# A change to a kernel

A Trainium2 kernel in Tile for eight cores. Each change is traced through the code before it is run; then its result is given, and at the end why.

## The inputs

From the reference program:

~~~python
kernel_name = 'mk_flamingo_gated_d1_seqx_r4_2f8323'
~~~

The reference program's inputs, by name, type and shape, before any split over the cores:

~~~text
x: bfloat16 [16, 128, 1024]
ctx_4096: bfloat16 [16, 128, 1024]
g_xattn: bfloat16 [1]
g_ffn: bfloat16 [1]
L0_xattn_Wq: bfloat16 [1024, 1024]
L0_xattn_bq: bfloat16 [1024]
L0_xattn_Wk: bfloat16 [1024, 1024]
L0_xattn_bk: bfloat16 [1024]
L0_ffn_A_w: bfloat16 [512, 1024]
L0_ffn_B_w: bfloat16 [1024, 512]
L0_ffn_Wq_w: bfloat16 [16, 1024]
L0_ffn_keys: bfloat16 [64, 16]
~~~

## The kernel

This version passes the check below.

~~~python
import concourse.bass as bass
from concourse import mybir
from concourse.libnrt import (
    PhysicalAddress,
    get_dma_mask_from_physical,
    logical_to_physical_core_id,
)
from concourse.masks import make_identity
BF = mybir.dt.bfloat16
F32 = mybir.dt.float32
AF = mybir.ActivationFunctionType
OP = mybir.AluOpType
AX = mybir.AxisListType
EPS = 1e-5
NEG = -3.0e38
ALL8 = ("core_a", "core_b", "hbm")
def input_shard_spec():
    return {
        "x": (ALL8, None, None),
        "ctx_4096": (ALL8, None, None),
        "L0_xattn_Wq": (None, ("core_a", "core_b")),
        "L0_xattn_Wk": (None, "hbm"),
        "L0_ffn_A_w": (ALL8, None),
        "L0_ffn_B_w": (ALL8, None),
    }
def _to_rank0(arm):
    rank = arm.logical % 8
    me = int(arm) % 128
    dst = logical_to_physical_core_id(arm.logical - rank, arm.node_id_4, trn_type="TRN2")
    pa = PhysicalAddress.from_phys(dst)
    return rank, pa, get_dma_mask_from_physical(me, dst)
def kernel(tc, ins, outs):
    nc = tc.nc
    x, ctx = ins["x"], ins["ctx_4096"]
    Wq, Wk = ins["L0_xattn_Wq"], ins["L0_xattn_Wk"]
    bq = ins["L0_xattn_bq"]
    A, B = ins["L0_ffn_A_w"], ins["L0_ffn_B_w"]
    Wr, keys = ins["L0_ffn_Wq_w"], ins["L0_ffn_keys"]
    gx, gf = ins["g_xattn"], ins["g_ffn"]
    out = outs[0]
    GROUPS = [list(range(8))]
    PIECES = ((0, 0, 512), (0, 512, 512), (1, 0, 256), (1, 512, 512), (1, 256, 256))
    HEAD = ((1, 2, 1), (2, 5, 2), (5, 7, 1), (3, 4, 1), (7, 8, 1))
    PART = ((1, 3, 1), (4, 7, 1), (3, 8, 4))
    TAIL = ((1, 2, 1), (2, 5, 2), (5, 7, 1), (3, 8, 4))
    RUNS = [[range(*g) for g in gs] for gs in (HEAD, HEAD, PART, TAIL, PART)]
    with (
        tc.sbuf_pool(name="main", bufs=1) as sb,
        tc.sbuf_pool(name="work", bufs=2) as wk,
        tc.psum_pool(name="ps", bufs=1) as ps,
        tc.psum_pool(name="acc", bufs=1) as pacc,
    ):
        m_cols = (128, 128, 256)
        mall = [sb.tile([128, 8, 2 * n + n // 128], BF, name=f"mall{j}") for j, n in enumerate(m_cols)]
        wall_a = sb.tile([128, 8, 512], BF, name="wall_a")
        wall_b = sb.tile([128, 8, 512], BF, name="wall_b")
        gat = [
            [sb.tile([128, len(g), PIECES[p][2]], BF, name=f"gat{p}_{g[0]}") for g in RUNS[p]] for p in range(5)
        ]
        wq_sb = sb.tile([128, 8, 256], BF, name="wq_sb")
        wk_sb = [sb.tile([128, 8, 256], BF, name=f"wk_sb{c}") for c in range(2)]
        bq_sb = sb.tile([128, 8], BF, name="bq_sb")
        xs = [sb.tile([128, 1024], BF, name=f"xs{b}") for b in range(2)]
        cs = [sb.tile([128, 1024], BF, name=f"cs{b}") for b in range(2)]
        a_sb = sb.tile([64, 1024], BF, name="a_sb")
        b_sb = sb.tile([128, 512], BF, name="b_sb")
        wr_sb = sb.tile([16, 1024], BF, name="wr_sb")
        key_sb = sb.tile([128, 128], BF, name="key_sb")
        g_sb = sb.tile([128, 2], BF, name="g_sb")
        ac = sb.tile([128, 1024], BF, name="ac")
        wrc = sb.tile([128, 1024], BF, name="wrc")
        warm = sb.tile([128, 512], BF, name="warm")
        for t in (warm, key_sb, ac, wrc):
            nc.vector.memset(t[:], 0.0)
        wq_v = Wq.rearrange("(p k) c -> p k c", k=8)
        wk_v = Wk.rearrange("(p k) c -> p k c", k=8)
        k_lo, k_hi = slice(0, 4), slice(4, 8)
        nc.sync.dma_start(wk_sb[0][:, k_lo, :], wk_v[:, k_lo, 0:256])
        nc.scalar.dma_start(wq_sb[:, k_lo, :], wq_v[:, k_lo, :])
        nc.sync.dma_start(wk_sb[0][:, k_hi, :], wk_v[:, k_hi, 0:256])
        nc.scalar.dma_start(wq_sb[:, k_hi, :], wq_v[:, k_hi, :])
        nc.scalar.dma_start(bq_sb[:], bq.rearrange("(p k) -> p k", k=8))
        nc.sync.dma_start(xs[0][:], x[0])
        nc.sync.dma_start(wk_sb[1][:, k_lo, :], wk_v[:, k_lo, 256:512])
        nc.sync.dma_start(wk_sb[1][:, k_hi, :], wk_v[:, k_hi, 256:512])
        nc.sync.dma_start(xs[1][:], x[1])
        nc.scalar.preload_act_table_set("natural_log_exp_and_others")
        nc.sync.dma_start(wr_sb[:], Wr[:, :])
        nc.sync.dma_start(key_sb[0:64, 0:16], keys[:, :])
        nc.sync.dma_start(g_sb[:, 0:1], gx[:].partition_broadcast(128))
        nc.sync.dma_start(g_sb[:, 1:2], gf[:].partition_broadcast(128))
        eps_t = sb.tile([128, 1], F32, name="eps_t")
        nc.vector.memset(eps_t[:], EPS)
        ident = sb.tile([128, 128], BF, name="ident")
        make_identity(nc, ident[:])
        turn, held = [0], set()
        def next_bank():
            while True:
                turn[0] = (turn[0] + 1) % 4
                if turn[0] not in held:
                    return f"bank{turn[0]}"
        x2p = [[pacc.tile([128, 512], F32, name=f"x2_{b}{h}") for h in range(2)] for b in range(2)]
        with tc.collective(
            replica_groups=GROUPS,
            shared_outs=[t[:] for t in (*mall, wall_a, wall_b, *(t for g in gat for t in g))],
            sems=5 + sum(len(runs) for runs in RUNS),
        ) as cc:
            s_m, s_wa, s_wb = cc.sems[0:3], cc.sems[3], cc.sems[4]
            s_g, at = [], 5
            for runs in RUNS:
                s_g.append(cc.sems[at : at + len(runs)])
                at += len(runs)
            def clear_banks():
                for i in range(7):
                    b, h = divmod(i % 4, 2)
                    nc.tensor.matmul(x2p[b][h][:], warm[:, 0:128], warm[:], start=True, stop=True)
            def keep_warm(n):
                pw = ps.tile([128, 512], F32, name="pw", tag=next_bank())
                for _ in range(n):
                    nc.tensor.matmul(pw[:], warm[:, 0:128], warm[:], start=True, stop=True)
            def m_acc(c, i):
                return x2p[0][0][:, i * 256 : (i + 1) * 256] if c == 0 else x2p[1][i][:, 0:256]
            def m_mm(c, k0, k1):
                for k in range(k0, k1):
                    for i in range(2):
                        nc.tensor.matmul(
                            m_acc(c, i), wq_sb[:, k, i * 128 : (i + 1) * 128], wk_sb[c][:, k, :],
                            start=False, stop=(k == 7), skip_group_check=True,
                        )
            def m_send(j, between=()):
                c, n = (0, 128) if j < 2 else (1, 256)
                c0 = 128 * j if j < 2 else 0
                mine = sb.tile([128, 2 * n + n // 128], BF, name=f"mine{j}")
                if c == 0:
                    nc.scalar.copy(
                        mine[:, 0:256].rearrange("p (i n) -> p i n", i=2),
                        x2p[0][0][:].rearrange("p (i n) -> p i n", i=2)[:, :, c0 : c0 + 128],
                    )
                else:
                    for i in range(2):
                        nc.scalar.copy(mine[:, i * 256 : (i + 1) * 256], m_acc(c, i))
                for f in between:
                    f()
                pu = ps.tile([128, 2], F32, name=f"pu{j}", tag=next_bank())
                for y in range(n // 128):
                    for k in range(8):
                        nc.tensor.matmul(
                            pu[:, y : y + 1], wk_sb[c][:, k, c0 + y * 128 : c0 + (y + 1) * 128], bq_sb[:, k : k + 1],
                            start=(k == 0), stop=(k == 7),
                        )
                nc.scalar.mul(mine[:, 2 * n : 2 * n + n // 128], pu[:, 0 : n // 128], 1.0 / 32)
                inc = cc.remote_dma_broadcast_einops(mall[j][:], mine[:], remote_sem=s_m[j], repeat="R p f -> S p R f")
                cc.wait_inc(s_m[j], inc, acquire=[mall[j][:]])
            xnT = sb.tile([128, 8, 2, 128], BF, name="xnT")
            rstd1 = [sb.tile([128, 1], F32, name=f"rstd1_{b}") for b in range(2)]
            h1 = [sb.tile([128, 1], F32, name=f"hl_{b}") for b in range(2)]
            st1 = [sb.tile([128, 2, 6], F32, name=f"st{b}") for b in range(2)]
            mv1 = [sb.tile([128, 2], F32, name=f"mv{b}") for b in range(2)]
            xn = [sb.tile([128, 1024], BF, name=f"xn{b}") for b in range(2)]
            def ln1_stats(b, h):
                nc.vector.bn_stats(st1[b][:, h, :], xs[b][:, h * 512 : (h + 1) * 512])
            def ln1_rstd(b):
                nc.vector.bn_aggr(mv1[b][:], st1[b][:].rearrange("p a b -> p (a b)"))
                ln = wk.tile([128, 1], F32, name="ln")
                nc.scalar.activation(ln[:], mv1[b][:, 1:2], AF.Ln, bias=eps_t[:])
                nc.scalar.activation(rstd1[b][:], ln[:], AF.Exp, scale=-0.5)
                nc.scalar.mul(h1[b][:], ln[:], 0.5)
            def ln1_xn(b):
                nc.vector.tensor_scalar(xn[b][:], xs[b][:], mv1[b][:, 0:1], rstd1[b][:], OP.subtract, OP.mult)
            def xn_trans(b):
                px = [ps.tile([128, 4, 128], BF, name=f"px{j}", tag=next_bank()) for j in range(2)]
                for k in range(8):
                    nc.tensor.transpose(px[k // 4][:, k % 4, :], xn[b][:, k * 128 : (k + 1) * 128], ident[:])
                nc.vector.tensor_copy(xnT[:, 0:4, b, :], px[0][:])
                (nc.vector.tensor_copy if b else nc.scalar.copy)(xnT[:, 4:8, b, :], px[1][:])
            wm_a = sb.tile([128, 512], BF, name="wm_a")
            wm_b = sb.tile([128, 512], BF, name="wm_b")
            asum = sb.tile([64, 1], F32, name="asum")
            def a_sum():
                nc.scalar.activation(ac[0:64, :], a_sb[:], AF.Identity, accum_out=asum[:])
            def a_center():
                nc.vector.tensor_scalar(asum[:], asum[:], 1.0 / 1024, None, OP.mult)
                nc.vector.tensor_scalar(ac[0:64, :], a_sb[:], asum[:], None, OP.subtract)
            def a_share():
                pa = ps.tile([128, 8, 64], F32, name="pa", tag=next_bank())
                for k in range(8):
                    nc.tensor.matmul(pa[:, k, :], ac[:, k * 128 : (k + 1) * 128], ident[:, 0:64], start=True, stop=True)
                nc.vector.tensor_copy(wm_a[:], pa[:].rearrange("p k n -> p (k n)"))
                inc = cc.remote_dma_broadcast_einops(wall_a[:], wm_a[:], remote_sem=s_wa, repeat="R p f -> S p R f")
                cc.wait_inc(s_wa, inc, acquire=[wall_a[:]])
            def b_share():
                pb = ps.tile([128, 4, 128], BF, name="pb", tag=next_bank())
                for k in range(4):
                    nc.tensor.transpose(pb[:, k, :], b_sb[:, k * 128 : (k + 1) * 128], ident[:])
                nc.scalar.mul(wm_b[:], pb[:].rearrange("p k n -> p (k n)"), tg[:, 1:2])
            def b_send():
                inc = cc.remote_dma_broadcast_einops(wall_b[:], wm_b[:], remote_sem=s_wb, repeat="R p f -> S p R f")
                cc.wait_inc(s_wb, inc, acquire=[wall_b[:]])
            gT = sb.tile([128, 8, 256], BF, name="gT")
            uf = [sb.tile([128, 2, n // 128], F32, name=f"uf{j}") for j, n in enumerate(m_cols)]
            flip = [0]
            T = [dict(), dict()]
            def g_tile(h, yy, b, act=None, bank=None, k0=0, k1=8):
                j, y2 = (yy, 0) if yy < 2 else (2, yy - 2)
                fresh = bank is not None
                if fresh:
                    c0 = 256 + h * 128
                    pg = x2p[1][bank][:, c0 : c0 + 128]
                elif k0:
                    pg = T[b]["pg", h, yy]
                else:
                    pg = ps.tile([128, 128], F32, name="pg", tag=next_bank())[:]
                T[b]["pg", h, yy] = pg
                for k in range(k0, k1):
                    ab, i = divmod(k, 2)
                    c0 = i * m_cols[j] + y2 * 128
                    nc.tensor.matmul(
                        pg, mall[j][:, ab * 2 + h, c0 : c0 + 128], xnT[:, k, b, :],
                        start=(k == 0 and not fresh), stop=(k == 7), skip_group_check=fresh,
                    )
                if k1 < 8:
                    return
                dst = gT[:, h * 4 + yy, b * 128 : (b + 1) * 128]
                flip[0] ^= 1
                if act is not None:
                    flip[0] = act
                if flip[0]:
                    nc.scalar.activation(dst, pg, AF.Identity, bias=uf[j][:, h, y2 : y2 + 1], scale=1.0 / 32)
                else:
                    nc.vector.tensor_scalar(dst, pg, 1.0 / 32, uf[j][:, h, y2 : y2 + 1], OP.mult, OP.add)
            cT = sb.tile([128, 8, 2, 128], BF, name="cT")
            def c_trans(b, j):
                pc = ps.tile([128, 4, 128], BF, name=f"pc{j}", tag=next_bank())
                for k in range(4):
                    c0 = (4 * j + k) * 128
                    nc.tensor.transpose(pc[:, k, :], cs[b][:, c0 : c0 + 128], ident[:])
                T[b]["pc"] = pc
                if not (b and j):
                    c_evac(b, j)
            def c_evac(b, j):
                (nc.scalar.copy if j else nc.vector.tensor_copy)(cT[:, 4 * j : 4 * j + 4, b, :], T[b]["pc"][:])
            tg = sb.tile([128, 2], F32, name="tg")
            tgr = [sb.tile([128, 1], F32, name=f"tgr{b}") for b in range(2)]
            def gates():
                neg1 = sb.tile([128, 2], F32, name="neg1")
                nc.gpsimd.memset(neg1[:], -1.0)
                nc.gpsimd.tensor_scalar(tg[:], g_sb[:], 40.0, None, OP.min)
                nc.scalar.activation(tg[:], tg[:], AF.Exp, scale=2.0)
                nc.gpsimd.tensor_scalar(tg[:], tg[:], 1.0, None, OP.add)
                nc.gpsimd.tensor_tensor(tg[:], tg[:], neg1[:], OP.pow)
                nc.gpsimd.tensor_scalar(tg[:], tg[:], -2.0, 1.0, OP.mult, OP.add)
                for b in range(2):
                    nc.gpsimd.tensor_scalar(tgr[b][:], tg[:, 0:1], rstd1[b][:], None, OP.mult)
                nc.gpsimd.tensor_scalar(tg[:, 1:2], tg[:, 1:2], 2.0, None, OP.mult)
            rsum = sb.tile([16, 1], F32, name="rsum")
            keyT = sb.tile([128, 64], BF, name="keyT")
            wrT = sb.tile([128, 8, 64], BF, name="wrT")
            def router_sum():
                nc.scalar.activation(wrc[0:16, :], wr_sb[:], AF.Identity, accum_out=rsum[:])
            def router_weights():
                nc.gpsimd.tensor_scalar(rsum[:], rsum[:], 1.0 / 1024, None, OP.mult)
                nc.gpsimd.tensor_scalar(wrc[0:16, :], wr_sb[:], rsum[:], None, OP.subtract)
            def router_keys_mm():
                T[0]["pk"] = pk = ps.tile([128, 64], F32, name="pk", tag=next_bank())
                nc.tensor.matmul(pk[:], key_sb[:], ident[:, 0:64], start=True, stop=True)
            def router_keys():
                nc.vector.tensor_copy(keyT[:], T[0]["pk"][:])
            def router_weights_mm():
                pr = ps.tile([128, 8, 64], F32, name="pr", tag=next_bank())
                for k in range(8):
                    nc.tensor.matmul(pr[:, k, :], wrc[:, k * 128 : (k + 1) * 128], keyT[:], start=True, stop=True)
                nc.scalar.copy(wrT[:], pr[:])
            def scores(b):
                d = T[b]
                d["pS"] = pS = ps.tile([128, 128], F32, name="pS", tag=next_bank())
                for k in range(8):
                    nc.tensor.matmul(
                        pS[:], gT[:, k, b * 128 : (b + 1) * 128], cT[:, k, b, :], start=(k == 0), stop=(k == 7)
                    )
            def row_max(b):
                T[b]["nmx"] = nmx = wk.tile([128, 1], F32, name="nmx")
                nc.vector.reduce_max(nmx[:], T[b]["pS"][:], axis=AX.X, negate=True)
            def softmax(b):
                d = T[b]
                nmx = d["nmx"]
                P = wk.tile([128, 128], BF, name="P")
                rs = wk.tile([128, 1], F32, name="rs")
                nc.scalar.activation(P[:], d["pS"][:], AF.Exp, bias=nmx[:], accum_out=rs[:])
                ri = wk.tile([128, 1], F32, name="ri")
                nc.vector.reciprocal(ri[:], rs[:])
                d["Pn"] = Pn = [wk.tile([128, 128], BF, name=f"Pn{j}") for j in range(2)]
                for j in (1, 0):
                    nc.vector.tensor_scalar(Pn[j][:], P[:], ri[:], tg[:, 0:1] if j else tgr[b][:], OP.mult, OP.mult)
            def x_part(b, h, eng):
                copy = nc.scalar.copy if eng == "act" else nc.vector.tensor_copy
                copy(x2p[b][h][:], xs[b][:, h * 512 : (h + 1) * 512])
            def p_trans(b, j):
                d = T[b]
                PT = d.setdefault("PT", [None, None])
                PT[j] = wk.tile([128, 128], BF, name=f"PT{j}")
                pT = ps.tile([128, 128], BF, name="pT", tag=next_bank())
                nc.tensor.transpose(pT[:], d["Pn"][j][:], ident[:])
                nc.vector.tensor_copy(PT[j][:], pT[:])
            def y_acc(b, h):
                acc = x2p[1][h] if not b else (x2p[0][0] if h else T[0]["pz"])
                return acc[:].rearrange("p (k t) -> p k t", k=4)
            def xn_part(b, h):
                nc.scalar.copy(y_acc(b, h), xnT[:, h * 4 : h * 4 + 4, b, :])
            def y_mm(b, h):
                d = T[b]
                if not h:
                    d["yT"] = wk.tile([128, 8, 128], BF, name="yT")
                pt = y_acc(b, h)
                for k in range(4):
                    c0 = (h * 4 + k) * 128
                    nc.tensor.matmul(
                        pt[:, k, :], cs[b][:, c0 : c0 + 128], d["PT"][0][:],
                        start=False, stop=True, skip_group_check=True,
                    )
                nc.scalar.copy(d["yT"][:, h * 4 : h * 4 + 4, :], pt)
            def x2_mm(b):
                for h in range(2):
                    nc.tensor.matmul(
                        x2p[b][h][:], T[b]["PT"][1][:], cs[b][:, h * 512 : (h + 1) * 512],
                        start=False, stop=True, skip_group_check=True,
                    )
            def stats2(b):
                d = T[b]
                st2 = wk.tile([128, 2, 6], F32, name="st2")
                for h in range(2):
                    nc.vector.bn_stats(st2[:, h, :], x2p[b][h][:])
                mv2 = wk.tile([128, 2], F32, name="mv2")
                ln2 = wk.tile([128, 1], F32, name="ln2")
                d["f"] = f = wk.tile([128, 1], F32, name="f")
                nc.vector.bn_aggr(mv2[:], st2[:].rearrange("p a b -> p (a b)"))
                nc.scalar.activation(ln2[:], mv2[:, 1:2], AF.Ln, bias=eps_t[:])
                nc.scalar.activation(f[:], ln2[:], AF.Exp, scale=-0.5, bias=h1[b][:])
            def ctx_router():
                pC = ps.tile([128, 64], F32, name="pC", tag=next_bank())
                for k in range(8):
                    nc.tensor.matmul(pC[:], cT[:, k, 1, :], wrT[:, k, :], start=(k == 0), stop=(k == 7))
                T[1]["cr"] = cr = sb.tile([128, 64], BF, name="cr")
                nc.scalar.copy(cr[:], pC[:])
            def x_router():
                T[1]["pR"] = pR = ps.tile([128, 64], F32, name="pR", tag=next_bank())[:]
                for k in range(8):
                    nc.tensor.matmul(
                        pR, xnT[:, k, 1, :], wrT[:, k, :], start=(k == 0), stop=False
                    )
            def p_router():
                nc.tensor.matmul(
                    T[1]["pR"], T[1]["PT"][0][:], T[1]["cr"][:], start=False, stop=True
                )
            def router_mm(b):
                d = T[b]
                pR = ps.tile([128, 64], F32, name="pR", tag=next_bank())[:]
                d["pR"] = pR
                for k in range(8):
                    nc.tensor.matmul(pR, d["yT"][:, k, :], wrT[:, k, :], start=(k == 0), stop=(k == 7))
            def top16(b):
                d = T[b]
                pR = d["pR"]
                m8 = wk.tile([128, 2, 8], F32, name="m8")
                r2 = wk.tile([128, 64], F32, name="r2")
                d["r3"] = r3 = wk.tile([128, 64], F32, name="r3")
                d["rm"] = rm = wk.tile([128, 64], F32, name="rm")
                nc.vector.max(m8[:, 0, :], pR)
                nc.vector.match_replace(r2[:], m8[:, 0, :], pR, NEG)
                nc.vector.tensor_scalar(rm[:], pR, m8[:, 0, 0:1], None, OP.subtract)
                nc.vector.max(m8[:, 1, :], r2[:])
                nc.vector.match_replace(r3[:], m8[:, 1, :], r2[:], NEG)
            def zmm(b, j):
                d = T[b]
                if b:
                    d[f"pz{j}"] = ps.tile([128, 256], F32, name=f"pz{j}", tag=next_bank())[:]
                else:
                    if not j:
                        d["pz"] = ps.tile([128, 512], F32, name="pz", tag=next_bank())
                        held.add(turn[0])
                    d[f"pz{j}"] = d["pz"][:, j * 256 : (j + 1) * 256]
                for k in range(8):
                    nc.tensor.matmul(
                        d[f"pz{j}"], d["yT"][:, k, :], wall_a[:, 4 * j : 4 * j + 4, k * 64 : (k + 1) * 64],
                        start=(k == 0 and (b > 0 or j == 0)), stop=(k == 7), skip_group_check=not b,
                    )
            def gate_exp(b):
                d = T[b]
                d["e"] = e = wk.tile([128, 64], F32, name="e")
                nc.scalar.activation(e[:], d["rm"][:], AF.Exp, scale=d["f"][:])
            def gate(b):
                d = T[b]
                ge = wk.tile([128, 64], F32, name="ge")
                gs = wk.tile([128, 1], F32, name="gs")
                nc.vector.scalar_tensor_tensor(ge[:], d["r3"][:], -1.0e38, d["e"][:], OP.is_lt, OP.mult, accum_out=gs[:])
                gi = wk.tile([128, 1], F32, name="gi")
                nc.vector.reciprocal(gi[:], gs[:])
                nc.vector.tensor_scalar(ge[:], ge[:], d["f"][:], None, OP.mult)
                d["zg"] = zg = [wk.tile([128, 32, 8], BF, name=f"zg{j}") for j in range(2)]
                d["gi"], d["ge"] = gi, ge
            def gate_z(b, j):
                d = T[b]
                nc.vector.scalar_tensor_tensor(
                    d["zg"][j][:], d[f"pz{j}"].rearrange("p (e r) -> p e r", r=8), d["gi"][:],
                    d["ge"][:, 32 * j : 32 * j + 32].unsqueeze(2).to_broadcast([128, 32, 8]), OP.mult, OP.mult,
                )
            def gate_trans(b, j):
                d = T[b]
                d[f"zT{j}"] = zT = wk.tile([128, 2, 128], BF, name=f"zT{j}")
                pq = ps.tile([128, 2, 128], BF, name="pq", tag=next_bank())
                zf = d["zg"][j][:].rearrange("p e r -> p (e r)")
                for k in range(2):
                    nc.tensor.transpose(pq[:, k, :], zf[:, k * 128 : (k + 1) * 128], ident[:])
                (nc.vector.tensor_copy if j else nc.scalar.copy)(zT[:], pq[:])
            def out_mm(b, c0, n, k0=0, k1=4):
                for k in range(k0, k1):
                    nc.tensor.matmul(
                        x2p[b][c0 // 512][:, c0 % 512 : c0 % 512 + n], T[b][f"zT{k // 2}"][:, k % 2, :],
                        wall_b[:, c0 // 128 : (c0 + n) // 128, k * 128 : (k + 1) * 128],
                        start=False, stop=(k == 3), skip_group_check=True,
                    )
            res = [sb.tile([128, 1024], BF, name=f"res{b}") for b in range(2)]
            def send(p, eng):
                b, c0, n = PIECES[p]
                r = res[b][:, c0 : c0 + n]
                copy = nc.scalar.copy if eng == "act" else nc.vector.tensor_copy
                copy(r, x2p[b][c0 // 512][:, c0 % 512 : c0 % 512 + n])
                for arm in tc.SwitchCoreId([mybir.EngineType.Pool]):
                    rank, pa_, mask = _to_rank0(arm)
                    if rank:
                        g = next(i for i, run in enumerate(RUNS[p]) if rank in run)
                        cc.remote_dma(
                            gat[p][g][:, RUNS[p][g].index(rank), :], r, remote_sem=s_g[p][g],
                            pid=pa_.pnc, routing_id=pa_.rid, dma_engine_mask=mask,
                        )
                    else:
                        for run, sem, t in zip(RUNS[p], s_g[p], gat[p]):
                            total = 0
                            for q in run:
                                src = logical_to_physical_core_id(arm.logical + q, arm.node_id_4, trn_type="TRN2")
                                total += bin(get_dma_mask_from_physical(src, int(arm) % 128)).count("1")
                            cc.wait_inc(sem, total, acquire=[t[:]])
            ov = out.rearrange("(r b) t d -> b t r d", b=2)
            def store_own(b, c0, n):
                (nc.scalar if b else nc.sync).dma_start(out[b][:, c0 : c0 + n], res[b][:, c0 : c0 + n])
            def store(p):
                b, c0, n = PIECES[p]
                for run, t in zip(RUNS[p], gat[p]):
                    nc.sync.dma_start(
                        ov[b, :, run[0] : run[-1] + 1 : run.step, c0 : c0 + n], t[:],
                        cond=(pid == 0), bounds_check="skip_entire_dma",
                    )
            L0 = ((0, 0), (1, 0), (0, 1), (1, 1))
            L1 = ((0, 2), (1, 2), (0, 3), (1, 3))
            with tc.manual_schedule():
                clear_banks()
                m_mm(0, 0, 8)
                ln1_stats(0, 0)
                ln1_stats(0, 1)
                m_send(0)
                m_send(1)
                nc.gpsimd.memset(a_sb[0:1, 0:1], 0.0)
                nc.sync.dma_start(a_sb[:], A[:, :])
                pid = nc.sync.partition_id()
                ln1_rstd(0)
                m_mm(1, 0, 8)
                ln1_xn(0)
                ln1_stats(1, 0)
                m_send(2, [lambda: xn_trans(0)])
                for b in range(2):
                    nc.gpsimd.memset(cs[b][0:1, 0:1], 0.0)
                    nc.sync.dma_start(cs[b][:], ctx[b])
                nc.gpsimd.memset(b_sb[0:1, 0:1], 0.0)
                nc.sync.dma_start(b_sb[:], B[:, :])
                nc.vector.tensor_copy(uf[0][:], mall[0][:, 0:2, 256:257])
                ln1_stats(1, 1)
                ln1_rstd(1)
                g_tile(*L0[0], 0, 0, None, 0, 4)
                g_tile(*L0[1], 0, 1, None, 0, 4)
                g_tile(*L0[0], 0, 0, None, 4, 8)
                nc.vector.tensor_copy(uf[1][:], mall[1][:, 0:2, 256:257])
                ln1_xn(1)
                g_tile(*L0[1], 0, 1, None, 4, 8)
                a_sum()
                g_tile(*L0[2], 0, 0)
                g_tile(*L0[3], 0, 1, None, 0, 4)
                xn_trans(1)
                g_tile(*L0[3], 0, 1, None, 4, 8)
                router_keys_mm()
                router_keys()
                a_center()
                gates()
                g_tile(*L0[0], 1, 0, 0)
                router_sum()
                xn_part(0, 0)
                router_weights()
                g_tile(*L0[1], 1, 0, 1)
                a_share()
                nc.vector.tensor_copy(uf[2][:], mall[2][:, 0:2, 512:514])
                x_part(0, 0, "dve")
                g_tile(*L1[0], 0, 0)
                xn_part(0, 1)
                g_tile(*L1[1], 0, 1)
                g_tile(*L1[2], 0, 1)
                g_tile(*L1[3], 0, 0)
                c_trans(0, 0)
                x_part(0, 1, "dve")
                c_trans(0, 1)
                b_share()
                b_send()
                g_tile(*L0[2], 1, 0, None, 0, 4)
                scores(0)
                row_max(0)
                g_tile(*L0[2], 1, 0, None, 4, 8)
                softmax(0)
                g_tile(*L0[3], 1, 1)
                router_weights_mm()
                g_tile(*L1[0], 1, 1)
                p_trans(0, 1)
                p_trans(0, 0)
                c_trans(1, 0)
                x2_mm(0)
                y_mm(0, 0)
                y_mm(0, 1)
                stats2(0)
                g_tile(*L1[1], 1, 0)
                c_trans(1, 1)
                router_mm(0)
                top16(0)
                nc.vector.memset(x2p[1][1][:, 384:512], 0.0)
                zmm(0, 0)
                zmm(0, 1)
                gate_exp(0)
                c_evac(1, 1)
                x_part(1, 0, "act")
                gate(0)
                gate_z(0, 0)
                gate_z(0, 1)
                g_tile(*L1[2], 1, 1)
                g_tile(*L1[3], 1, 1, 1)
                gate_trans(0, 0)
                gate_trans(0, 1)
                x_part(1, 1, "act")
                scores(1)
                row_max(1)
                softmax(1)
                xn_part(1, 0)
                out_mm(0, 0, 512)
                send(0, "act")
                store_own(0, 0, 512)
                store(0)
                ctx_router()
                xn_part(1, 1)
                p_trans(1, 1)
                out_mm(0, 512, 512, 0, 1)
                p_trans(1, 0)
                out_mm(0, 512, 512, 1, 2)
                x2_mm(1)
                y_mm(1, 0)
                held.clear()
                y_mm(1, 1)
                x_router()
                p_router()
                stats2(1)
                out_mm(0, 512, 512, 2, 4)
                zmm(1, 0)
                top16(1)
                gate_exp(1)
                send(1, "act")
                store_own(0, 512, 512)
                store(1)
                gate(1)
                gate_z(1, 0)
                zmm(1, 1)
                gate_trans(1, 0)
                gate_z(1, 1)
                gate_trans(1, 1)
                out_mm(1, 0, 256)
                send(2, "act")
                store_own(1, 0, 256)
                out_mm(1, 512, 512)
                send(3, "act")
                store_own(1, 512, 512)
                out_mm(1, 256, 256)
                send(4, "dve")
                store_own(1, 256, 256)
                store(2)
                store(3)
                store(4)
~~~

## The check

Each version is built for the chip and then run in the instruction-level simulator with its race detector on. The run must end, and the outputs must be finite and agree with the reference within bounds. A version can fail by a data race, a semaphore race, a deadlock, NaN or inf, wrong values, a read of memory that it has not written, or a refusal by the build. The simulator fills memory that was never written with NaN and refuses most reads of bytes that still belong to an earlier tile. Tile gives a tile its slot at its first write; tiles of one tag take their slots in the order in which the code first writes them, while other ready work may be reordered; a deadlock over slots is found when the kernel is built.

## Change 1, to the kernel above

~~~diff
--- before.py
+++ after.py
@@ -64,13 +64,12 @@
         cs = [sb.tile([128, 1024], BF, name=f"cs{b}") for b in range(2)]
         a_sb = sb.tile([64, 1024], BF, name="a_sb")
         b_sb = sb.tile([128, 512], BF, name="b_sb")
-        wr_sb = sb.tile([16, 1024], BF, name="wr_sb")
+        wr_sb = sb.tile([128, 1024], BF, name="wr_sb")
         key_sb = sb.tile([128, 128], BF, name="key_sb")
         g_sb = sb.tile([128, 2], BF, name="g_sb")
         ac = sb.tile([128, 1024], BF, name="ac")
-        wrc = sb.tile([128, 1024], BF, name="wrc")
         warm = sb.tile([128, 512], BF, name="warm")
-        for t in (warm, key_sb, ac, wrc):
+        for t in (warm, key_sb, ac, wr_sb):
             nc.vector.memset(t[:], 0.0)
         wq_v = Wq.rearrange("(p k) c -> p k c", k=8)
         wk_v = Wk.rearrange("(p k) c -> p k c", k=8)
@@ -85,7 +84,7 @@
         nc.sync.dma_start(wk_sb[1][:, k_hi, :], wk_v[:, k_hi, 256:512])
         nc.sync.dma_start(xs[1][:], x[1])
         nc.scalar.preload_act_table_set("natural_log_exp_and_others")
-        nc.sync.dma_start(wr_sb[:], Wr[:, :])
+        nc.sync.dma_start(wr_sb[0:16, :], Wr[:, :])
         nc.sync.dma_start(key_sb[0:64, 0:16], keys[:, :])
         nc.sync.dma_start(g_sb[:, 0:1], gx[:].partition_broadcast(128))
         nc.sync.dma_start(g_sb[:, 1:2], gf[:].partition_broadcast(128))
@@ -255,21 +254,39 @@
             rsum = sb.tile([16, 1], F32, name="rsum")
             keyT = sb.tile([128, 64], BF, name="keyT")
             wrT = sb.tile([128, 8, 64], BF, name="wrT")
+            wr_raw = sb.tile([128, 8, 64], F32, name="wr_raw")
+            wr_junk = sb.tile([16, 1024], BF, name="wr_junk")
+            wr_shift = sb.tile([128, 64], F32, name="wr_shift")
+            wr_mean = sb.tile([128, 2, 128], BF, name="wr_mean")
             def router_sum():
-                nc.scalar.activation(wrc[0:16, :], wr_sb[:], AF.Identity, accum_out=rsum[:])
+                nc.scalar.activation(wr_junk[:], wr_sb[0:16, :], AF.Identity, accum_out=rsum[:])
+            def router_means():
+                hi, lo = wr_mean[0:16, 0, :], wr_mean[0:16, 1, :]
+                nc.gpsimd.memset(wr_mean[:], 0.0)
+                nc.gpsimd.tensor_scalar(rsum[:], rsum[:], 1.0 / 1024, None, OP.mult)
+                nc.gpsimd.tensor_scalar(hi, hi, rsum[:], None, OP.add)
+                nc.gpsimd.tensor_scalar(lo, hi, -1.0, rsum[:], OP.mult, OP.add)
+            def router_keys_mm():
+                T[0]["pk"] = pk = x2p[0][0][:, 0:64]
+                nc.tensor.matmul(pk, key_sb[:], ident[:, 0:64], start=False, stop=True, skip_group_check=True)
+            def router_keys():
+                nc.vector.tensor_copy(keyT[:], T[0]["pk"])
+            def router_raw():
+                pr = x2p[0][1][:].rearrange("p (k n) -> p k n", k=8)
+                for k in range(8):
+                    nc.tensor.matmul(
+                        pr[:, k, :], wr_sb[:, k * 128 : (k + 1) * 128], keyT[:],
+                        start=False, stop=True, skip_group_check=True,
+                    )
+                nc.scalar.copy(wr_raw[:], pr)
             def router_weights():
-                nc.gpsimd.tensor_scalar(rsum[:], rsum[:], 1.0 / 1024, None, OP.mult)
-                nc.gpsimd.tensor_scalar(wrc[0:16, :], wr_sb[:], rsum[:], None, OP.subtract)
-            def router_keys_mm():
-                T[0]["pk"] = pk = ps.tile([128, 64], F32, name="pk", tag=next_bank())
-                nc.tensor.matmul(pk[:], key_sb[:], ident[:, 0:64], start=True, stop=True)
-            def router_keys():
-                nc.vector.tensor_copy(keyT[:], T[0]["pk"][:])
-            def router_weights_mm():
-                pr = ps.tile([128, 8, 64], F32, name="pr", tag=next_bank())
-                for k in range(8):
-                    nc.tensor.matmul(pr[:, k, :], wrc[:, k * 128 : (k + 1) * 128], keyT[:], start=True, stop=True)
-                nc.scalar.copy(wrT[:], pr[:])
+                pm = ps.tile([128, 64], F32, name="pm", tag=next_bank())
+                for i in range(2):
+                    nc.tensor.matmul(pm[:], wr_mean[:, i, :], keyT[:], start=(i == 0), stop=(i == 1))
+                nc.scalar.copy(wr_shift[:], pm[:])
+                nc.gpsimd.tensor_tensor(
+                    wrT[:], wr_raw[:], wr_shift[:].unsqueeze(1).to_broadcast([128, 8, 64]), OP.subtract
+                )
             def scores(b):
                 d = T[b]
                 d["pS"] = pS = ps.tile([128, 128], F32, name="pS", tag=next_bank())
@@ -465,7 +482,7 @@
                 m_mm(1, 0, 8)
                 ln1_xn(0)
                 ln1_stats(1, 0)
-                m_send(2, [lambda: xn_trans(0)])
+                m_send(2, [router_keys_mm, lambda: xn_trans(0)])
                 for b in range(2):
                     nc.gpsimd.memset(cs[b][0:1, 0:1], 0.0)
                     nc.sync.dma_start(cs[b][:], ctx[b])
@@ -474,29 +491,30 @@
                 nc.vector.tensor_copy(uf[0][:], mall[0][:, 0:2, 256:257])
                 ln1_stats(1, 1)
                 ln1_rstd(1)
+                router_keys()
                 g_tile(*L0[0], 0, 0, None, 0, 4)
                 g_tile(*L0[1], 0, 1, None, 0, 4)
                 g_tile(*L0[0], 0, 0, None, 4, 8)
                 nc.vector.tensor_copy(uf[1][:], mall[1][:, 0:2, 256:257])
                 ln1_xn(1)
                 g_tile(*L0[1], 0, 1, None, 4, 8)
+                router_raw()
                 a_sum()
                 g_tile(*L0[2], 0, 0)
                 g_tile(*L0[3], 0, 1, None, 0, 4)
                 xn_trans(1)
                 g_tile(*L0[3], 0, 1, None, 4, 8)
-                router_keys_mm()
-                router_keys()
                 a_center()
                 gates()
                 g_tile(*L0[0], 1, 0, 0)
                 router_sum()
                 xn_part(0, 0)
-                router_weights()
+                router_means()
                 g_tile(*L0[1], 1, 0, 1)
                 a_share()
                 nc.vector.tensor_copy(uf[2][:], mall[2][:, 0:2, 512:514])
                 x_part(0, 0, "dve")
+                g_tile(*L0[2], 1, 0, None, 0, 4)
                 g_tile(*L1[0], 0, 0)
                 xn_part(0, 1)
                 g_tile(*L1[1], 0, 1)
@@ -507,13 +525,12 @@
                 c_trans(0, 1)
                 b_share()
                 b_send()
-                g_tile(*L0[2], 1, 0, None, 0, 4)
                 scores(0)
                 row_max(0)
                 g_tile(*L0[2], 1, 0, None, 4, 8)
                 softmax(0)
                 g_tile(*L0[3], 1, 1)
-                router_weights_mm()
+                router_weights()
                 g_tile(*L1[0], 1, 1)
                 p_trans(0, 1)
                 p_trans(0, 0)
~~~

### Trace

1. Hunks in order.
   - H1: `wr_sb` grows to [128, 1024], is zeroed in place of `wrc`, and `wrc` goes.
   - H2: the Wr load targets `wr_sb[0:16, :]`.
   - H3: new `wr_raw`, `wr_junk`, `wr_shift`, `wr_mean`; `router_means`, `router_raw` and a new `router_weights`. `pk` moves to `x2p[0][0][:, 0:64]` and the raw product to `x2p[0][1]`. `pm` takes a rotating bank.
   - H4: `router_keys_mm` is called inside `m_send(2, ...)`.
   - H5: `router_keys` and `router_raw` move up, `router_means` takes the old `router_weights` place, and `g_tile(*L0[2], 1, 0, None, 0, 4)` moves ahead of the four L1 tiles of b=0.
   - H6: that call leaves its old place before `scores(0)`, and `router_weights()` replaces `router_weights_mm()`.

2. H1 and H2. Could `router_raw` read unwritten rows of `wr_sb`? `for t in (warm, key_sb, ac, wr_sb): nc.vector.memset(t[:], 0.0)` writes all 128 rows, and the load then writes rows 0 to 15. The memset and the load overlap, so Tile orders them. No printed line reads `wrc` any more. Closed by the memset.

3. H3, the mean path. `nc.gpsimd.memset(wr_mean[:], 0.0)` comes first, then `hi = 0 + rsum` rounded to bf16, then `lo = -hi + rsum`. `rsum` is written by `router_sum`, which is called two calls before `router_means`. In `router_weights`, both matmuls contract `wr_mean` with `keyT`: every output row holds the sum over keys of mean times key, which is the term to subtract from the raw product. `wr_shift` is [128, 64], broadcast to [128, 8, 64]. The shapes agree and the algebra is right.

4. Are the GpSimd operands legal? The Trainium skill's PSUM page states that GpSimd cannot touch PSUM. `nc.gpsimd.tensor_tensor(wrT[:], wr_raw[:], wr_shift...)` reads only SBUF tiles, because ScalarE first copies `pr` and `pm` out. That closes it. Space grows by wr_raw 2048 + wr_junk 2048 + wr_shift 256 + wr_mean 512 - wrc 2048 = 2816 bytes per partition, which is small.

5. H3 and H4, the bits under `pk`. The matmul is `nc.tensor.matmul(pk, key_sb[:], ident[:, 0:64], start=False, ...)`. What lies in `x2p[0][0][:, 0:64]` at that time? `clear_banks` runs seven `start=True` matmuls of zeros, with i = 0 and i = 4 on (0, 0), i = 1 and 5 on (0, 1), i = 3 on (1, 1). This leaves zeros with the bits set. Then `m_mm(0, 0, 8)` accumulates through `m_acc(0, i)`, which is `x2p[0][0][:, i * 256 : (i + 1) * 256]`: i = 0 covers columns 0 to 255. `m_send(0)` and `m_send(1)` only read with `nc.scalar.copy`.

6. Does any line clear those columns before `router_keys_mm`? Between `m_send(1)` and the call in `m_send(2)` stand `m_mm(1, 0, 8)`, which writes `x2p[1][i]`, and the statistics. None writes `x2p[0][0]`. The PSUM page has a matmul without the first flag add where the bit is set. So `pk` becomes keys plus the first 64 columns of the Wq·Wk product, and `keyT` carries that sum into `router_raw` and `router_weights`. This is a finite error that reaches the choice of the top 16. Finding: wrong values, if the kernel runs.

7. `router_raw` writes `x2p[0][1]`, all 512 columns, `start=False`. The last writes there are the zero matmuls of `clear_banks`, so adding onto zero is correct. `x_part(0, 1, "dve")` later overwrites the whole bank after `nc.scalar.copy(wr_raw[:], pr)`, and Tile orders that write after the read. Likewise `x_part(0, 0, "dve")` follows `router_keys`. Closed.

8. H5 and H6, rotating banks. `ps` has `bufs=1`, so each tag bank0 to bank3 holds one tile. `held` is empty until `zmm(0, 0)`. Counting `turn` from 0:
   - pu0 takes 1, pu1 takes 2, px0 takes 3, px1 takes 0, pu2 takes 1.
   - b=0 tiles L0[0], L0[1], L0[2], L0[3] take 2, 3, 0, 1.
   - `xn_trans(1)` takes 2 and 3.
   - L0[0] and L0[1] for b=1 name a fixed bank and take none; `pk` and `router_raw` no longer take one.
   - `pa` takes 0.
   - The moved L0[2] half for b=1 takes bank1.

9. How long does that bank1 tile live? The first half stops at `if k1 < 8: return`, with no evacuation. Its remaining accessors are the matmuls k = 4 to 7 and the read into `gT`, in `g_tile(*L0[2], 1, 0, None, 4, 8)`, which still stands after `row_max(0)`. Between the halves come L1[0] on bank2, L1[1] on bank3, L1[2] on bank0 and L1[3] on bank1, then pc0 on 2, pc1 on 3, pb on 0 and pS on 1.

10. Can L1[3] get bank1? `pg = ps.tile(..., tag=next_bank())[:]` needs the slot at its first matmul. The release of the earlier tile waits for all its accessors, including the second half. The second half is later on the same TensorE queue, inside `with tc.manual_schedule():`. In the written order L1[3]'s first matmul waits for the release, and the release waits for matmuls queued behind it. That is a cycle.

11. Does the old position show the same pattern? Before the change, `pk` took 0, `pa` 1, the L1 tiles 2, 3, 0, 1, pc 2 and 3, pb 0, the half tile 1 and pS 2, and then the half was closed. Only one tile came between the halves, on another bank. Three intervening tiles would be the limit; the change makes eight.

12. Could reordering rescue it? The second half needs only `mall[1]` and `xnT`, both ready, so a free scheduler could move it before L1[3]. `manual_schedule` names the written order as the schedule; its body is not printed, so this is the remaining uncertainty. Even if rescued, step 6 still stands.

13. Other halves: L0[3] for b=0 on bank1 spans only px0 on 2 and px1 on 3 before it is closed, which is safe. L0[0] and L0[1] on 2 and 3 close before bank 2 comes round again. `pm` takes a bank and is evacuated at once.

14. Weighing. Two faults stand: the slot cycle on bank1, met when the build lays out the schedule, and stale Wq·Wk sums in `pk`, met only at the output comparison. The first comes earlier. Forecast: a deadlock over the bank1 slot, with wrong values as the alternative should the scheduler reorder.

Verdict before the run: it deadlocks (chance of passing: 2 in 100).

### Result

The version deadlocked.

~~~text
concourse.bass_interp.DeadlockException: Deadlock detected!
Tile pg_491 (needed by I-492, InstMatmult from kernel.py::216) is waiting for a slot of tag 'bank1' of pool 'ps' (bufs=1); all of that tag's slots are held by pg_455.
If the tiles on a line above must be live at the same time, raise bufs= for their tag or give some of them another tag.
Core 0, ins I-493, InstMatmult from kernel.py::216 deadlocked waiting for instruction I-492, InstMatmult from kernel.py::216 to start in instruction I-493
Core 0, ins I-494, InstMatmult from kernel.py::216 deadlocked waiting for instruction I-493, InstMatmult from kernel.py::216 to start in instruction I-494
Core 0, ins I-500, InstTensorScalarPtr from kernel.py::229 deadlocked waiting for instruction I-499, InstMatmult from kernel.py::216 to complete in instruction I-500
Core 0, ins I-502, InstMatmult from kernel.py::235 deadlocked waiting for instruction I-499, InstMatmult from kernel.py::216 to start in instruction I-502
Core 0, ins I-503, InstMatmult from kernel.py::235 deadlocked waiting for instruction I-502, InstMatmult from concourse/kernels
~~~

## Trying a fix

Steps 8 to 10 found it: `pg_455` is the bank1 tile of the moved L0[2] half, and `pg_491` is L1[3]'s, whose first matmul is I-492. The moved call set it off. A repair must keep bank1 out of rotation until the second half closes. Step 6's stale sums under `pk` need a zero fill too.

~~~diff
--- before.py
+++ after.py
@@ -269,4 +269,5 @@
             def router_keys_mm():
                 T[0]["pk"] = pk = x2p[0][0][:, 0:64]
+                nc.vector.memset(pk, 0.0)
                 nc.tensor.matmul(pk, key_sb[:], ident[:, 0:64], start=False, stop=True, skip_group_check=True)
             def router_keys():
@@ -516,4 +517,5 @@
                 x_part(0, 0, "dve")
                 g_tile(*L0[2], 1, 0, None, 0, 4)
+                held.add(turn[0])
                 g_tile(*L1[0], 0, 0)
                 xn_part(0, 1)
@@ -529,4 +531,5 @@
                 row_max(0)
                 g_tile(*L0[2], 1, 0, None, 4, 8)
+                held.clear()
                 softmax(0)
                 g_tile(*L0[3], 1, 1)
~~~

With bank1 held, the eight tiles between the halves take 2, 3, 0, 2, 3, 0, 2, 3, and each is emptied before its bank returns. The hold ends before `zmm(0, 0)` adds its own. The memset leaves the written bits set, so `pk` adds onto zero and later accumulation in that bank is unharmed. No space is added. The untested GpSimd broadcast subtraction and the rounding in the router remain the risk. Chance of passing: 85 in 100.

The patched version passed the check.

The run confirms that the patched version builds and agrees with the reference; it was not run on a chip. "A repair must keep bank1 out of rotation" is too strong: closing the half before bank1 is drawn again also serves. The patch keeps the early half but gives up one of the four banks while it is open, and the `pk` matmul now waits for a memset. No run tested hold or memset alone.

## Why change 1 failed

Each tag has one slot, and a tile frees it only after its last accessor; the rule comes from `bufs=1`, the message and the code. Before the change the half opened after `pb`, and only `pS`, on another bank, was drawn before the half closed. The build of the failing version stops, so no program exists and nothing reaches a chip.

The trace in hindsight. The forecast was right, and steps 8 to 10 decided it. One phrase is false: in step 3 the contraction runs over the 16 rows of `wr_mean` that hold means, separately for each of the 64 keys, and not over keys; the step's verdict on the algebra stands. Step 12 left open whether `manual_schedule` lets the second half move ahead; its body is not printed, and the deadlock settles that no such move was made. The second fault, in step 6, was not run by itself: `x2p[0][0]` still held the Wq·Wk sum under `pk`. The patched version does not have it: the memset zeroes those 64 columns after the copy of `m_send(0)` has read them, and it leaves the written bits set.

To carry over. When a change under a manual schedule with one slot per tag puts more tiles between a tile's first write and its last access, recount the rotating tags over that stretch and check that none of the tiles between draws the same tag.
